# A change to a kernel

A Trainium2 kernel in Tile for eight cores. Each change is traced through the code before it is run; then its result is given, and at the end why.

## The inputs

From the reference program:

~~~python
kernel_name = 'mk_adaln_d1_jaxref_r8_be7687'
~~~

The reference program's inputs, by name, type and shape, before any split over the cores:

~~~text
L0_attn_out: bfloat16 [16, 512, 128]
L0_attn_W_write: bfloat16 [128, 128]
L0_attn_W_read: bfloat16 [128, 128]
L0_attn_decay: bfloat16 [2]
L0_attn_log_alpha: bfloat16 [2]
L0_ffn_router_w: bfloat16 [8, 128]
L0_ffn_w1: bfloat16 [8, 256, 128]
L0_ffn_b1: bfloat16 [8, 256]
L0_ffn_w2: bfloat16 [8, 128, 256]
L0_ffn_b2: bfloat16 [8, 128]
L0_c: bfloat16 [16, 128]
L0_wmod: bfloat16 [128, 768]
~~~

## The kernel

This version passes the check below.

~~~python
import concourse.bass as bass
from concourse import mybir
from concourse.libnrt import PhysicalAddress, logical_to_physical_core_id
from concourse.replica_groups import get_dma_mask_from_physical
ALL = ("core_a", "core_b", "hbm")
BF = mybir.dt.bfloat16
F32 = mybir.dt.float32
ACT = mybir.ActivationFunctionType
ALU = mybir.AluOpType
POOL = mybir.EngineType.Pool
SP = mybir.EngineType.SP
def input_shard_spec():
    return {
        "L0_attn_out": (ALL, None, None),
        "L0_c": (ALL, None),
    }
def _chip(arm):
    base = arm.logical - arm.logical % 8
    phys = [logical_to_physical_core_id(base + r, arm.node_id_4) for r in range(8)]
    return arm.logical % 8, phys
def kernel(tc, ins, outs):
    nc = tc.nc
    out = outs[0]
    x_d = ins["L0_attn_out"]
    groups = [list(range(8))]
    V, A, G_, T = nc.vector, nc.scalar, nc.gpsimd, nc.tensor
    with (
        tc.sbuf_pool(name="const", bufs=1) as cp,
        tc.sbuf_pool(name="work", bufs=2) as wp,
        tc.sbuf_pool(name="hmp", bufs=8) as hp,
        tc.sbuf_pool(name="hsp", bufs=4) as hsp,
        tc.psum_pool(name="acc", bufs=1) as accp,
        tc.psum_pool(name="big", bufs=2) as pp,
        tc.psum_pool(name="mmp", bufs=4) as mp,
        tc.tile_pool(name="dr", bufs=1, space=bass.MemoryType.DRAM) as dp,
    ):
        recv = [dp.tile([7, n, 128], BF, name=f"recv{i}") for i, n in enumerate((512, 256, 256))]
        osb = cp.tile([128, 8, 128], BF, name="osb")
        def ps(name, dt=F32, n=512):
            return pp.tile([128, n], dt, name=name, tag="big")
        def pm(name, dt=F32, n=512):
            return mp.tile([128, n], dt, name=name, tag="mm")
        x = [cp.tile([128, 4, 128], BF, name=f"x{b}") for b in range(2)]
        cst = cp.tile([2, 128], BF, name="cst")
        rwst = cp.tile([8, 128], BF, name="rwst")
        b2st = cp.tile([8, 128], BF, name="b2st")
        b1st = cp.tile([8, 256], BF, name="b1st")
        dec = cp.tile([128, 2], BF, name="dec")
        lal = cp.tile([128, 2], BF, name="lal")
        wmod = cp.tile([128, 768], BF, name="wmod")
        wwr = cp.tile([128, 128], BF, name="wwr")
        wrd = cp.tile([128, 128], BF, name="wrd")
        w1n = cp.tile([128, 8, 2, 128], BF, name="w1n")
        w2n = cp.tile([128, 8, 256], BF, name="w2n")
        w1v = ins["L0_ffn_w1"][:, :, :].rearrange("e (p c) d -> p e c d", c=2)
        w2v = ins["L0_ffn_w2"][:, :, :].rearrange("e h f -> h e f")
        sched = tc.manual_schedule()
        sched.__enter__()
        A.dma_start(out=dec[:], in_=ins["L0_attn_decay"][:].partition_broadcast(128))
        A.dma_start(out=wrd[:], in_=ins["L0_attn_W_read"][:, :])
        A.preload_act_table_set("natural_log_exp_and_others")
        for j in (0, 2):
            nc.sync.dma_start(out=x[0][:, j : j + 2, :], in_=x_d[0, 128 * j : 128 * j + 256, :].rearrange("(j p) d -> p j d", p=128))
        nc.sync.dma_start(out=wmod[:], in_=ins["L0_wmod"][:, :])
        nc.sync.dma_start(out=wwr[:], in_=ins["L0_attn_W_write"][:, :])
        nc.sync.dma_start(out=x[1][:], in_=x_d[1, :, :].rearrange("(j p) d -> p j d", p=128))
        for q in range(2):
            nc.sync.dma_start(out=w1n[:, 4 * q : 4 * q + 4, :, :], in_=w1v[:, 4 * q : 4 * q + 4, :, :])
        for q in range(2):
            nc.sync.dma_start(out=w2n[:, 4 * q : 4 * q + 4, :], in_=w2v[:, 4 * q : 4 * q + 4, :])
        zt = cp.tile([128, 512], BF, name="zt")
        V.memset(zt[:], 0.0)
        ident = cp.tile([128, 128], BF, name="ident")
        V.memset(ident[:], 1.0)
        epsc = cp.tile([128, 1], F32, name="epsc")
        V.memset(epsc[:], 1e-5)
        mhalf = cp.tile([128, 4], F32, name="mhalf")
        V.memset(mhalf[:], -0.5)
        hT = cp.tile([128, 2, 514], BF, name="hT")
        V.memset(hT[:, :, 0:2], 0.0)
        wrT = cp.tile([128, 2, 128], BF, name="wrT")
        V.memset(wrT[:], 0.0)
        ones = cp.tile([128, 128], BF, name="ones")
        V.memset(ones[:], 1.0)
        G_.dma_start(out=cst[:], in_=ins["L0_c"][:, :])
        G_.dma_start(out=lal[:], in_=ins["L0_attn_log_alpha"][:].partition_broadcast(128))
        G_.affine_select(out=ident[:], in_=ident[:], compare_op=ALU.is_equal, fill=0.0, base=0,
                         pattern=[[-1, 128]], channel_multiplier=1)
        diff = cp.tile([128, 128], F32, name="diff")
        G_.iota(diff[:], pattern=[[1, 128]], base=-1, channel_multiplier=-1, allow_small_or_imprecise_dtypes=True)
        kcol = cp.tile([128, 1], F32, name="kcol")
        G_.iota(kcol[:], pattern=[[0, 1]], base=127, channel_multiplier=-1, allow_small_or_imprecise_dtypes=True)
        ramp = cp.tile([128, 384], F32, name="ramp")
        G_.iota(ramp[:], pattern=[[1, 384]], base=0, channel_multiplier=0, allow_small_or_imprecise_dtypes=True)
        with tc.collective(replica_groups=groups, shared_outs=[t[:] for t in recv], sems=3) as cc:
            def warm(k, n=512):
                t = pm("warm")
                for _ in range(k):
                    T.matmul(t[:, 0:n], lhsT=zt[:, 0:128], rhs=zt[:, 0:n], start=True, stop=True)
            nmr = [cp.tile([128, 4], F32, name=f"nmr{b}") for b in range(2)]
            def norm_a(b, src, js):
                for j in js:
                    A.activation(xn[0][b][:, j, :], src[:, j, :], ACT.Identity, scale=rs[0][b][:, j : j + 1], bias=nmr[b][:, j : j + 1])
            def nmr_v(b):
                V.scalar_tensor_tensor(out=nmr[b][:], in0=mv[0][b][:, :, 0], scalar=-1.0, in1=rs[0][b][:], op0=ALU.mult, op1=ALU.mult)
            warm(5)
            st = [[cp.tile([128, 4, 6], F32, name=f"st{k}{b}") for b in range(2)] for k in range(2)]
            mv = [[cp.tile([128, 4, 2], F32, name=f"mv{k}{b}") for b in range(2)] for k in range(2)]
            rs = [[cp.tile([128, 4], F32, name=f"rs{k}{b}") for b in range(2)] for k in range(2)]
            xn = [[cp.tile([128, 4, 128], BF, name=f"xn{k}{b}") for b in range(2)] for k in range(2)]
            def bn(k, b, src, js=range(4)):
                for j in js:
                    V.bn_stats(out=st[k][b][:, j, :], in_=src[:, j, :])
            def aggr(k, b):
                for j in range(4):
                    V.bn_aggr(out=mv[k][b][:, j, :], in_=st[k][b][:, j, :])
            def rstd_ln(k, b):
                A.activation(rs[k][b][:], mv[k][b][:, :, 1], ACT.Ln, bias=epsc[:])
            def rstd_exp(k, b):
                A.activation(rs[k][b][:], rs[k][b][:], ACT.Exp, scale=-0.5)
            def rstd_pool(k, b):
                V.tensor_scalar(out=rs[k][b][:], in0=mv[k][b][:, :, 1], scalar1=1e-5, scalar2=None, op0=ALU.add)
                G_.tensor_tensor(out=rs[k][b][:], in0=rs[k][b][:], in1=mhalf[:], op=ALU.pow)
            def norm(k, b, src, js=range(4), eng=V):
                for j in js:
                    eng.tensor_scalar(out=xn[k][b][:, j, :], in0=src[:, j, :], scalar1=mv[k][b][:, j, 0:1],
                                      scalar2=rs[k][b][:, j : j + 1], op0=ALU.subtract, op1=ALU.mult)
            def trans(k, b):
                tp = ps("tp", BF)
                for j in range(4):
                    T.transpose(tp[:, 128 * j : 128 * j + 128], xn[k][b][:, j, :], ident[:])
                return tp
            edec = cp.tile([128, 2], F32, name="edec")
            nlg = cp.tile([128, 2], F32, name="nlg")
            lg = cp.tile([128, 2], F32, name="lg")
            lgc = cp.tile([128, 1], F32, name="lgc")
            cT = cp.tile([128, 2], F32, name="cT")
            sg = cp.tile([128, 2], F32, name="sg")
            sf = cp.tile([128, 2], F32, name="sf")
            sc = cp.tile([128, 2, 2], BF, name="sc")
            mod = cp.tile([128, 6, 2], F32, name="mod")
            opc = cp.tile([128, 6, 2], F32, name="opc")
            sgn = cp.tile([128, 6, 2], F32, name="sgn")
            clp = cp.tile([128, 6, 2], F32, name="clp")
            gat = cp.tile([128, 6, 2], F32, name="gat")
            al = cp.tile([128, 2], F32, name="al")
            M = cp.tile([128, 2, 128], F32, name="M")
            gp = cp.tile([128, 2], F32, name="gp")
            G = cp.tile([128, 3, 128], BF, name="G")
            dga = cp.tile([128, 2, 128], BF, name="dga")
            dgb = cp.tile([128, 2, 128], BF, name="dgb")
            A0 = cp.tile([128, 2, 128], BF, name="A0")
            Wc = cp.tile([128, 2, 2, 128], BF, name="Wc")
            rwT = cp.tile([128, 8], BF, name="rwT")
            b1T = cp.tile([128, 2, 8], F32, name="b1T")
            gbrow = cp.tile([128, 2, 128], F32, name="gbrow")
            W1T = cp.tile([128, 16, 128], BF, name="W1T")
            W2T = cp.tile([128, 16, 128], BF, name="W2T")
            CB = cp.tile([128, 8, 1024], BF, name="CB")
            h2T = cp.tile([128, 1024], BF, name="h2T")
            x1 = [accp.tile([128, 4, 128], F32, name=f"x1_{b}") for b in range(2)]
            x1s = cp.tile([128, 8, 128], F32, name="x1s")
            def evac(eng, o, i):
                if eng is A:
                    A.copy(o, i)
                else:
                    V.tensor_copy(out=o, in_=i)
            def ln1_out(b, tp):
                if b:
                    V.tensor_scalar(out=hT[:, b, 2:514], in0=tp[:], scalar1=opc[:, 1, b : b + 1], scalar2=mod[:, 0, b : b + 1],
                                    op0=ALU.mult, op1=ALU.add)
                    return
                A.activation(hT[:, b, 2:514], tp[:], ACT.Identity, scale=opc[:, 1, b : b + 1], bias=mod[:, 0, b : b + 1])
            def w_src(which, i):
                return w1n[:, i // 2, i % 2, :] if which == 1 else w2n[:, i // 2, i % 2 :: 2]
            def w_T(which, q, t):
                for i in range(8):
                    T.transpose(t[:, 128 * i : 128 * i + 128], w_src(which, 8 * q + i), ident[:])
            def w_ev(which, q, t, eng, half=None):
                dst = (W1T if which == 1 else W2T)[:, 8 * q : 8 * q + 8, :].rearrange("p a b -> p (a b)")
                sl = slice(0, 1024) if half is None else slice(512 * half, 512 * half + 512)
                evac(eng, dst[:, sl], t[:, sl])
            def build_small(alloc, eng):
                sp = alloc("st2", BF, 32)
                T.transpose(sp[:, 0:8], rwst[:], ident[0:8, 0:8])
                for c in range(2):
                    T.transpose(sp[:, 8 + 8 * c : 16 + 8 * c], b1st[:, c::2], ident[0:8, 0:8])
                evac(eng, rwT[:], sp[:, 0:8])
                evac(eng, b1T[:], sp[:, 8:24].rearrange("p (c k) -> p c k", c=2))
            def build_dgb():
                for b in range(2):
                    V.tensor_scalar(out=dgb[:, b, :], in0=ident[:], scalar1=gat[:, 5, b : b + 1], scalar2=None, op0=ALU.mult)
            gbt = {}
            def gbrow_m():
                gbt[0] = ps("gbp")
                T.matmul(gbt[0][:, 0:256], lhsT=ones[:], rhs=dgb[:].rearrange("p a b -> p (a b)"), start=True, stop=True)
            def gbrow_e():
                V.tensor_copy(out=gbrow[:].rearrange("p a b -> p (a b)"), in_=gbt[0][:, 0:256])
            def H(b, n, sh=0):
                return hT[:, b, 2 - sh + 128 * n : 130 - sh + 128 * n]
            hTg, wkg, vv, SM, Pm = {}, {}, {}, {}, {}
            def a_hTg(b, es=range(3)):
                for e in es:
                    t = wp.tile([128, 3 - e, 128], BF, name=f"hTg{e}")
                    G_.tensor_tensor(out=t[:], in0=hT[:, b, 2 + 128 * (e + 1) : 514].rearrange("p (n c) -> p n c", c=128),
                                     in1=G[:, e : e + 1, :].to_broadcast([128, 3 - e, 128]), op=ALU.mult)
                    hTg[b, e] = t
            wkt, ppt = {}, {}
            def a_wc(b, eng):
                evac(eng, Wc[:, b, :, :].rearrange("p h o -> p (h o)"), wct[b])
            wct = {}
            def a_wkm(b):
                wkt[b] = ps("wkp", F32, 384)
                for n in range(3):
                    T.matmul(wkt[b][:, 128 * n : 128 * n + 128], lhsT=H(b, n, 1), rhs=ident[:], start=(n == 0), stop=(n == 2))
            def a_wke(b):
                wkg[b] = wp.tile([128, 3, 2, 64], BF, name="wkg")
                V.tensor_tensor(out=wkg[b][:], in0=wkt[b][:].rearrange("p (n h d) -> p n h d", n=3, h=2),
                                in1=gp[:].unsqueeze(1).unsqueeze(3).to_broadcast([128, 3, 2, 64]), op=ALU.mult)
            vpt = {}
            def a_vm(b, q):
                if q == 0:
                    vv[b] = wp.tile([128, 4, 2, 128], BF, name="vv")
                vpt[b, q] = pm("vps")
                for n in range(2):
                    T.matmul(vpt[b, q][:, 256 * n : 256 * n + 256], lhsT=H(b, 2 * q + n),
                             rhs=Wc[:, b, :, :].rearrange("p h o -> p (h o)"), start=(n == 0), stop=(n == 1))
            def a_ve(b, eng, q):
                evac(eng, vv[b][:, 2 * q : 2 * q + 2, :, :].rearrange("p a h o -> p (a h o)"), vpt[b, q][:])
            spt = {}
            def a_sm(b):
                SM[b] = wp.tile([128, 2, 4, 128], BF, name="SM")
                spt[b] = [pm("sps")[:] for h in range(2)]
                for h in range(2):
                    a_sm1(b, h)
            def a_sm1(b, h):
                if b:
                    if h == 0:
                        SM[b] = wp.tile([128, 2, 4, 128], BF, name="SM")
                        spt[b] = {}
                    spt[b][h] = ps("sps")[:]
                sl = slice(64 * h, 64 * h + 64)
                for n in range(4):
                    T.matmul(spt[b][h][:, 128 * n : 128 * n + 128], lhsT=H(b, n, 1)[sl], rhs=H(b, n)[sl],
                             start=(n == 0), stop=(n == 3))
            def a_se(b):
                for h in range(2):
                    a_se1(b, h)
            def a_se1(b, h):
                    V.tensor_tensor(out=SM[b][:, h, :, :], in0=spt[b][h].rearrange("p (n c) -> p n c", n=4),
                                    in1=M[:, h : h + 1, :].to_broadcast([128, 4, 128]), op=ALU.mult)
            def a_pm(b):
                Pp = ppt[b] = ps("Pp", F32, 384)
                for n in range(3):
                    for h in range(2):
                        sl = slice(64 * h, 64 * h + 64)
                        T.matmul(Pp[sl, 128 * n : 128 * n + 128], lhsT=wkg[b][:, n, h, :], rhs=vv[b][:, n, h, :],
                                 start=(n == 0), stop=(n == 2))
            def a_pe(b, eng):
                Pm[b] = wp.tile([128, 3, 128], BF, name="Pm")
                evac(eng, Pm[b][:].rearrange("p a b -> p (a b)"), ppt[b][:])
            def a_x1a(b):
                X = x1[b]
                T.matmul(X[:].rearrange("p a b -> p (a b)"), lhsT=ident[:], rhs=x[b][:].rearrange("p a b -> p (a b)"),
                         start=True, stop=False)
                for n in range(4):
                    T.matmul(X[:, n, :], lhsT=H(b, n), rhs=dga[:, b, :], start=False, stop=False)
            def a_x1b(b):
                for h in range(2):
                    for n in range(4):
                        T.matmul(x1[b][:, n, :], lhsT=SM[b][:, h, n, :], rhs=vv[b][:, n, h, :], start=False, stop=False)
            def a_x1c(b):
                for n in range(1, 4):
                    for m in range(n):
                        T.matmul(x1[b][:, n, :], lhsT=hTg[b, n - 1 - m][:, m, :], rhs=Pm[b][:, m, :], start=False,
                                 stop=(n == 3 and m == 2))
            def ln2_out(b, eng, tp):
                o = h2T[:, 512 * b : 512 * b + 512]
                if eng is A:
                    A.activation(o, tp[:], ACT.Identity, scale=opc[:, 4, b : b + 1], bias=mod[:, 3, b : b + 1])
                else:
                    V.tensor_scalar(out=o, in0=tp[:], scalar1=opc[:, 4, b : b + 1], scalar2=mod[:, 3, b : b + 1],
                                    op0=ALU.mult, op1=ALU.add)
            rt = {}
            lpt, upt = {}, {}
            def r_lm(b):
                lp = lpt[b] = ps("lp", F32, 32)
                for n in range(4):
                    o = 512 * b + 128 * n
                    T.matmul(lp[:, 8 * n : 8 * n + 8], lhsT=h2T[:, o : o + 128], rhs=rwT[:], start=(n == 0), stop=(n == 3))
            def r_top(b):
                lg8 = lpt[b][:].rearrange("p (n e) -> p n e", n=4)
                mx = wp.tile([128, 4, 8], F32, name="mx")
                for n in range(4):
                    V.max(out=mx[:, n, :], in_=lg8[:, n, :])
                ms = wp.tile([128, 4, 1], F32, name="ms")
                V.tensor_tensor(out=ms[:], in0=mx[:, :, 0:1], in1=mx[:, :, 1:2], op=ALU.add)
                mk = wp.tile([128, 4, 8], F32, name="mk")
                V.tensor_tensor(out=mk[:], in0=lg8, in1=mx[:, :, 1:2].to_broadcast([128, 4, 8]), op=ALU.is_ge)
                z = wp.tile([128, 4, 8], F32, name="z")
                V.scalar_tensor_tensor(out=z[:], in0=ms[:].to_broadcast([128, 4, 8]), scalar=-0.5, in1=lg8,
                                       op0=ALU.mult, op1=ALU.add)
                th = wp.tile([128, 4, 8], F32, name="th")
                rt[b] = th, mk, z, wp.tile([128, 4, 8], BF, name="u")
            def r_tanh(b):
                th, mk, z, u = rt[b]
                A.activation(th[:], z[:], ACT.Tanh)
            uT = [cp.tile([8, 512], BF, name=f"uT{b}") for b in range(2)]
            def r_u(b):
                th, mk, z, u = rt[b]
                V.scalar_tensor_tensor(out=u[:], in0=th[:], scalar=1.0, in1=mk[:], op0=ALU.add, op1=ALU.mult)
            def r_up(b):
                u = rt[b][3]
                up = upt[b] = ps("up")
                for n in range(4):
                    T.matmul(up[0:8, 128 * n : 128 * n + 128], lhsT=u[:, n, :], rhs=ident[:], start=(n == 0), stop=(n == 3))
            def r_ut(b):
                V.tensor_copy(out=uT[b][:], in_=upt[b][0:8, :])
                for e in range(8):
                    nc.sync.dma_start(out=CB[:, e, 512 * b : 512 * b + 512], in_=uT[b][e : e + 1, :].unsqueeze(1).to_broadcast([1, 128, 512]))
            def y_b2(b):
                for n in range(4):
                    T.matmul(x1[b][:, n, :], lhsT=uT[b][:, 128 * n : 128 * n + 128], rhs=b2st[:], start=(n == 0), stop=False,
                             skip_group_check=True)
            units = [(e, 0, 512) for e in range(8)] + [(e, 512, 512) for e in range(7)] + [(7, 512, 256), (7, 768, 256)]
            steps = []
            for k, (e, t0, tn) in enumerate(units):
                steps += [(k, c, 0, tn) for c in range(2)]
            mt, hmt, hst = {}, {}, {}
            def mm1(s):
                k, c, o0, n = steps[s]
                e, t0, tn = units[k]
                mt[s] = pm("mm")
                if 9 <= s < 9:
                    T.matmul(mt[s][:, 0:256], lhsT=zt[:, 0:128], rhs=zt[:, 0:256], start=True, stop=True)
                for o in range(0, n, 512):
                    w = min(512, n - o)
                    T.matmul(mt[s][:, o : o + w], lhsT=W1T[:, 2 * e + c, :], rhs=h2T[:, t0 + o0 + o : t0 + o0 + o + w],
                             start=True, stop=True)
            def gelu(s):
                k, c, o0, n = steps[s]
                e, t0, tn = units[k]
                if k not in hmt:
                    hmt[k] = hp.tile([128, 2, 512], BF, name="hmid")
                A.activation(hmt[k][:, c, o0 : o0 + n], mt.pop(s)[:, 0:n], ACT.Gelu, bias=b1T[:, c, e : e + 1])
            def gate(k, eng=V, cs=(0, 2), ts=None):
                e, t0, tn = units[k]
                if k not in hst:
                    hst[k] = hsp.tile([128, 2, 512], BF, name="hs")
                a, z = cs
                i, j = ts or (0, tn)
                eng.tensor_tensor(out=hst[k][:, a:z, i:j], in0=hmt[k][:, a:z, i:j],
                                  in1=CB[:, e : e + 1, t0 + i : t0 + j].to_broadcast([128, z - a, j - i]), op=ALU.mult)
            def mm2(k, cs=(0, 1), blks=None):
                e, t0, tn = units[k]
                for c in cs:
                    for blk in blks or range(t0 // 128, (t0 + tn) // 128):
                        o = 128 * blk - t0
                        T.matmul(x1[blk // 4][:, blk % 4, :], lhsT=hst[k][:, c, o : o + 128], rhs=W2T[:, 2 * e + c, :],
                                 start=False, stop=False, skip_group_check=True)
            def finish_rows(b, n0, n1):
                n = n1 - n0
                t = wp.tile([128, 4, 128], F32, name="yt")
                V.tensor_tensor(out=t[:, 0:n, :], in0=x1[b][:, n0:n1, :], in1=gbrow[:, b : b + 1, :].to_broadcast([128, n, 128]),
                                op=ALU.mult)
                V.tensor_tensor(out=osb[:, 4 * b + n0 : 4 * b + n1, :], in0=t[:, 0:n, :], in1=x1s[:, 4 * b + n0 : 4 * b + n1, :],
                                op=ALU.add)
            def send(piece, t0, tn):
                b, o0 = divmod(t0, 512)
                tok = "(j p) d -> p j d"
                src = osb[:, t0 // 128 : (t0 + tn) // 128, :]
                for arm in tc.SwitchCoreId([POOL, SP], n=512):
                    r, phys = _chip(arm)
                    if r == 0:
                        cc.wait_entry_barrier(synchronizes=[recv[piece][:]])
                        total = sum(get_dma_mask_from_physical(phys[k], phys[0]).bit_count() for k in range(1, 8))
                        cc.wait_inc(cc.sems[piece], total, acquire=[recv[piece][:]])
                        nc.sync.dma_start(out=out[2 + b :: 2, o0 : o0 + tn, :], in_=recv[piece][:])
                    else:
                        dst = PhysicalAddress.from_phys(phys[0])
                        cc.remote_dma(recv[piece][r - 1, :, :].rearrange(tok, p=128), src, remote_sem=cc.sems[piece],
                                      pid=dst.pnc, routing_id=dst.rid,
                                      dma_engine_mask=get_dma_mask_from_physical(phys[r], phys[0]))
            wx = x1[1][:].rearrange("p a b -> p (a b)").bitcast(BF)
            A.activation(edec[:], dec[:], ACT.Exp, scale=-1.0)
            stp = ps("stp", BF, 128)
            T.transpose(stp[:, 0:2], cst[:], ident[0:2, 0:2])
            bn(0, 0, x[0], (0, 1))
            V.tensor_copy(out=cT[:], in_=stp[:, 0:2])
            A.activation(sg[:], cT[:], ACT.Exp, scale=-1.0)
            A.activation(nlg[:], edec[:], ACT.Ln, bias=1.0)
            A.activation(sg[:], sg[:], ACT.Ln, bias=1.0)
            bn(0, 0, x[0], (2, 3))
            G_.tensor_scalar(out=lg[:], in0=nlg[:], scalar1=-1.0, scalar2=None, op0=ALU.mult)
            for h in range(2):
                sl = slice(64 * h, 64 * h + 64)
                G_.tensor_scalar(out=lgc[sl, :], in0=nlg[sl, h : h + 1], scalar1=-1.0, scalar2=None, op0=ALU.mult)
            A.activation(al[:], lal[:], ACT.Exp)
            A.activation(sg[:], sg[:], ACT.Exp, scale=-1.0)
            G_.dma_start(out=rwst[:], in_=ins["L0_ffn_router_w"][:, :])
            G_.dma_start(out=b1st[:], in_=ins["L0_ffn_b1"][:, :])
            G_.dma_start(out=b2st[:], in_=ins["L0_ffn_b2"][:, :])
            aggr(0, 0)
            A.activation(gp[:, 0:1], kcol[:], ACT.Exp, scale=lg[:, 0:1])
            rstd_ln(0, 0)
            A.activation(gp[:, 1:2], kcol[:], ACT.Exp, scale=lg[:, 1:2])
            rstd_exp(0, 0)
            warm(1)
            wrp = ps("wrp", BF, 128)
            T.transpose(wrp[:], wrd[:], ident[:])
            V.tensor_tensor(out=sc[:, 0, :], in0=cT[:], in1=sg[:], op=ALU.mult)
            V.tensor_tensor(out=sf[:], in0=cT[:], in1=sg[:], op=ALU.mult)
            V.tensor_scalar(out=wrT[0:64, 0, :], in0=wrp[0:64, :], scalar1=al[0:64, 0:1], scalar2=None, op0=ALU.mult)
            V.tensor_tensor(out=sc[:, 1, :], in0=sf[:], in1=sc[:, 0, :], op=ALU.subtract)
            V.tensor_scalar(out=wrT[64:128, 1, :], in0=wrp[64:128, :], scalar1=al[64:128, 1:2], scalar2=None, op0=ALU.mult)
            nmr_v(0)
            warm(4, 256)
            mps = ps("mps", F32, 24)
            for i in range(6):
                T.matmul(mps[:, 4 * i : 4 * i + 4], lhsT=wmod[:, 128 * i : 128 * i + 128],
                         rhs=sc[:].rearrange("p a b -> p (a b)"), start=(i == 0), stop=(i == 5))
            a0p = ps("a0p", F32, 256)
            for h in range(2):
                T.matmul(a0p[:, 128 * h : 128 * h + 128], lhsT=wrT[:, h, :], rhs=wwr[:], start=(h == 0), stop=(h == 1))
            warm(2, 256)
            norm_a(0, x[0], (3,))
            norm(0, 0, x[0], (0,))
            V.tensor_reduce(out=mod[:], in_=mps[:].rearrange("p (i s b) -> p i b s", i=6, s=2),
                            axis=mybir.AxisListType.X, op=ALU.add)
            norm(0, 0, x[0], (1, 2))
            V.scalar_tensor_tensor(out=clp[:], in0=mod[:], scalar=-1.0, in1=mod[:], op0=ALU.mult, op1=ALU.max)
            V.tensor_scalar(out=sgn[:], in0=mod[:], scalar1=0.0, scalar2=0.5, op0=ALU.is_ge, op1=ALU.subtract)
            V.tensor_scalar(out=opc[:], in0=mod[:], scalar1=1.0, scalar2=None, op0=ALU.add)
            V.scalar_tensor_tensor(out=gat[:], in0=clp[:], scalar=0.25, in1=sgn[:], op0=ALU.max, op1=ALU.mult)
            A.activation(G[:].rearrange("p a b -> p (a b)"), ramp[:], ACT.Exp, scale=lgc[:])
            A.copy(A0[:].rearrange("p h d -> p (h d)"), a0p[:])
            tp0 = trans(0, 0)
            for b in range(2):
                V.tensor_scalar(out=dga[:, b, :], in0=ident[:], scalar1=gat[:, 2, b : b + 1], scalar2=2.0,
                                op0=ALU.mult, op1=ALU.mult)
            def decay_mask(h):
                A.activation(M[:, h, :], diff[:], ACT.Exp, scale=lg[:, h : h + 1])
                G_.affine_select(out=M[:, h, :], in_=M[:, h, :], compare_op=ALU.is_gt, fill=0.0, base=0,
                                 pattern=[[1, 128]], channel_multiplier=-1)
            ln1_out(0, tp0)
            w_T(1, 0, wx)
            for b in range(2):
                wct[b] = pm("wcp")[:, 0:256] if b == 0 else ps("wcp", F32, 256)[:]
                for h in range(2):
                    T.matmul(wct[b][:, 128 * h : 128 * h + 128], lhsT=A0[:, h, :], rhs=dga[:, b, :],
                             start=(h == 0), stop=(h == 1))
            a_hTg(0, (2,))
            decay_mask(0)
            decay_mask(1)
            a_hTg(0, (0, 1))
            a_wc(0, V)
            a_wc(1, A)
            bn(0, 1, x[1], (0,))
            a_wkm(0)
            a_sm(0)
            a_vm(0, 0)
            a_vm(0, 1)
            a_x1a(0)
            a_wke(0)
            a_se(0)
            a_ve(0, A, 0)
            a_ve(0, A, 1)
            w_ev(1, 0, wx, A, 0)
            a_pm(0)
            a_x1b(0)
            a_pe(0, A)
            w_ev(1, 0, wx, A, 1)
            bn(0, 1, x[1], (1, 2, 3))
            aggr(0, 1)
            rstd_ln(0, 1)
            rstd_exp(0, 1)
            a_x1c(0)
            bn(1, 0, x1[0], (0, 1))
            nmr_v(1)
            bn(1, 0, x1[0], (2, 3))
            w1q = pm("w1q", BF, 1024)
            w_T(1, 1, w1q)
            w_T(2, 0, wx)
            aggr(1, 0)
            norm_a(1, x[1], (0,))
            rstd_ln(1, 0)
            rstd_exp(1, 0)
            norm_a(1, x[1], (1, 2))
            A.preload_act_table_set("gelu_and_others")
            norm(0, 1, x[1], (3,))
            w_ev(1, 1, w1q, V, 0)
            build_small(ps, V)
            warm(4)
            tp1 = trans(0, 1)
            norm(1, 0, x1[0])
            w_ev(1, 1, w1q, V, 1)
            tp2 = trans(1, 0)
            ln2_out(0, V, tp2)
            ln1_out(1, tp1)
            a_hTg(1)
            mm1(0)
            r_lm(0)
            a_vm(1, 0)
            mm1(1)
            a_vm(1, 1)
            a_wkm(1)
            mm1(2)
            a_sm1(1, 0)
            a_sm1(1, 1)
            def x1s_ev(b):
                A.copy(x1s[:, 4 * b : 4 * b + 4, :].rearrange("p a b -> p (a b)"), x1[b][:].rearrange("p a b -> p (a b)"))
            def w2q_T():
                ev["w2q"] = ps("w2q", BF, 1024)
                w_T(2, 1, ev["w2q"])
            def own(k):
                A.dma_start(out=out[k // 2, 256 * (k % 2) : 256 * (k % 2) + 256, :].rearrange("(j p) d -> p j d", p=128),
                            in_=osb[:, 2 * k : 2 * k + 2, :])
            def d(f, *a):
                return lambda: f(*a)
            def finish(k):
                piece, b, n0, n1, t0, tn = fin[k]
                finish_rows(b, n0, n1)
                send(piece, t0, tn)
            ev = {
                0: [d(r_top, 0), d(a_wke, 1), d(a_se1, 1, 0), d(a_ve, 1, A, 0)],
                1: [d(r_tanh, 0), d(r_u, 0), lambda: w_ev(2, 0, wx, V), d(a_ve, 1, A, 1), d(r_up, 0), d(r_ut, 0), d(a_pm, 1), d(a_x1a, 1)],
                2: [d(a_pe, 1, V), d(a_se1, 1, 1), d(build_dgb)],
                3: [d(a_x1b, 1)],
                4: [d(a_x1c, 1), d(bn, 1, 1, x1[1]), d(aggr, 1, 1), d(rstd_pool, 1, 1)],
                6: [d(w2q_T), d(gate, 0)],
                7: [lambda: w_ev(2, 1, ev["w2q"], V), d(gate, 1), d(gbrow_m)],
                8: [d(x1s_ev, 1), d(norm, 1, 1, x1s[:, 4:8, :]), d(gbrow_e), d(gate, 2, G_)],
                9: [d(x1s_ev, 0)],
                10: [lambda: ln2_out(1, V, trans(1, 1)), d(y_b2, 0), d(mm2, 0), d(gate, 3)],
                11: [d(r_lm, 1), d(r_top, 1), d(mm2, 1)],
                12: [d(gate, 4), d(mm2, 3), d(gate, 5, G_)],
                13: [d(r_tanh, 1), d(r_u, 1), d(gate, 6)],
                14: [d(r_up, 1), d(r_ut, 1), d(mm2, 4)],
                15: [d(mm2, 2), d(gate, 7)],
                16: [d(mm2, 6)],
                17: [d(mm2, 5)],
                18: [d(mm2, 7), d(y_b2, 1), d(finish, 0)],
                19: [d(gate, 8)],
                20: [d(mm2, 8, (0,)), d(gate, 9)],
                21: [d(mm2, 8, (1,))],
                22: [d(gate, 10), d(mm2, 9, (0,))],
                23: [d(mm2, 9, (1,))],
                24: [d(gate, 11), d(mm2, 10, (0,))],
                25: [d(mm2, 10, (1,))],
                26: [d(gate, 12), d(mm2, 11, (0,))],
                27: [d(mm2, 11, (1,))],
                28: [d(gate, 13), d(mm2, 12, (0,))],
                29: [d(gate, 14, V, (0, 1)), d(mm2, 12, (1,))],
                30: [d(gate, 14, V, (1, 2)), d(mm2, 13, (0,))],
                31: [d(gate, 15), d(mm2, 13, (1,)), d(mm2, 14, (0,))],
                32: [d(gate, 16, V, (0, 1)), d(mm2, 14, (1,), (4, 5)), d(mm2, 15)],
            }
            fin = {0: (0, 0, 0, 4, 0, 512), 1: (1, 1, 0, 2, 512, 256), 2: (2, 1, 2, 4, 768, 256)}
            LA = 3
            for s in range(len(steps)):
                gelu(s)
                if s + LA < len(steps):
                    mm1(s + LA)
                for f in ev.get(s, ()):
                    f()
            gate(16, V, (1, 2))
            mm2(14, (1,), (6, 7))
            mm2(16)
            finish_rows(1, 0, 2)
            send(*fin[1][0::4], fin[1][5])
            finish_rows(1, 2, 4)
            send(*fin[2][0::4], fin[2][5])
            for k in range(4):
                own(k)
            sched.__exit__(None, None, None)
~~~

## The check

Each version is built for the chip and then run in the instruction-level simulator with its race detector on. The run must end, and the outputs must be finite and agree with the reference within bounds. A version can fail by a data race, a semaphore race, a deadlock, NaN or inf, wrong values, a read of memory that it has not written, or a refusal by the build. The simulator fills memory that was never written with NaN and refuses most reads of bytes that still belong to an earlier tile. Tile gives a tile its slot at its first write; tiles of one tag take their slots in the order in which the code first writes them, while other ready work may be reordered; a deadlock over slots is found when the kernel is built.

## Change 1, to the kernel above

~~~diff
--- before.py
+++ after.py
@@ -250,7 +250,7 @@
                     V.tensor_tensor(out=SM[b][:, h, :, :], in0=spt[b][h].rearrange("p (n c) -> p n c", n=4),
                                     in1=M[:, h : h + 1, :].to_broadcast([128, 4, 128]), op=ALU.mult)
             def a_pm(b):
-                Pp = ppt[b] = ps("Pp", F32, 384)
+                Pp = ppt[b] = (pm if b else ps)("Pp", F32, 384)
                 for n in range(3):
                     for h in range(2):
                         sl = slice(64 * h, 64 * h + 64)
@@ -487,6 +487,7 @@
             rstd_exp(1, 0)
             norm_a(1, x[1], (1, 2))
             A.preload_act_table_set("gelu_and_others")
+            w_ev(2, 0, wx, A)
             norm(0, 1, x[1], (3,))
             w_ev(1, 1, w1q, V, 0)
             build_small(ps, V)
@@ -501,9 +502,9 @@
             mm1(0)
             r_lm(0)
             a_vm(1, 0)
+            a_wkm(1)
             mm1(1)
             a_vm(1, 1)
-            a_wkm(1)
             mm1(2)
             a_sm1(1, 0)
             a_sm1(1, 1)
@@ -523,37 +524,39 @@
                 send(piece, t0, tn)
             ev = {
                 0: [d(r_top, 0), d(a_wke, 1), d(a_se1, 1, 0), d(a_ve, 1, A, 0)],
-                1: [d(r_tanh, 0), d(r_u, 0), lambda: w_ev(2, 0, wx, V), d(a_ve, 1, A, 1), d(r_up, 0), d(r_ut, 0), d(a_pm, 1), d(a_x1a, 1)],
-                2: [d(a_pe, 1, V), d(a_se1, 1, 1), d(build_dgb)],
-                3: [d(a_x1b, 1)],
-                4: [d(a_x1c, 1), d(bn, 1, 1, x1[1]), d(aggr, 1, 1), d(rstd_pool, 1, 1)],
-                6: [d(w2q_T), d(gate, 0)],
-                7: [lambda: w_ev(2, 1, ev["w2q"], V), d(gate, 1), d(gbrow_m)],
-                8: [d(x1s_ev, 1), d(norm, 1, 1, x1s[:, 4:8, :]), d(gbrow_e), d(gate, 2, G_)],
-                9: [d(x1s_ev, 0)],
-                10: [lambda: ln2_out(1, V, trans(1, 1)), d(y_b2, 0), d(mm2, 0), d(gate, 3)],
-                11: [d(r_lm, 1), d(r_top, 1), d(mm2, 1)],
-                12: [d(gate, 4), d(mm2, 3), d(gate, 5, G_)],
-                13: [d(r_tanh, 1), d(r_u, 1), d(gate, 6)],
-                14: [d(r_up, 1), d(r_ut, 1), d(mm2, 4)],
-                15: [d(mm2, 2), d(gate, 7)],
-                16: [d(mm2, 6)],
+                1: [d(r_tanh, 0), d(r_u, 0), d(a_ve, 1, A, 1), d(a_se1, 1, 1), d(a_pm, 1), d(r_up, 0),
+                    d(a_pe, 1, V), d(r_ut, 0), d(a_x1a, 1)],
+                2: [d(a_x1b, 1)],
+                3: [d(a_x1c, 1), d(bn, 1, 1, x1[1]), d(aggr, 1, 1), d(rstd_pool, 1, 1)],
+                4: [d(w2q_T), d(build_dgb)],
+                5: [lambda: w_ev(2, 1, ev["w2q"], V)],
+                6: [d(x1s_ev, 1), d(gbrow_m)],
+                7: [d(gbrow_e), d(norm, 1, 1, x1s[:, 4:8, :]), d(gate, 0)],
+                8: [d(x1s_ev, 0), d(gate, 2, G_), lambda: ln2_out(1, V, trans(1, 1)), d(gate, 1)],
+                9: [d(y_b2, 0), d(mm2, 0), d(r_lm, 1)],
+                10: [d(r_top, 1)],
+                11: [d(mm2, 1)],
+                12: [d(r_tanh, 1), d(r_u, 1), d(gate, 3), d(gate, 5, G_), d(mm2, 2)],
+                13: [d(r_up, 1), d(r_ut, 1)],
+                14: [d(mm2, 3), d(gate, 4)],
+                15: [d(mm2, 4), d(gate, 6)],
+                16: [d(mm2, 6), d(gate, 7)],
                 17: [d(mm2, 5)],
-                18: [d(mm2, 7), d(y_b2, 1), d(finish, 0)],
-                19: [d(gate, 8)],
-                20: [d(mm2, 8, (0,)), d(gate, 9)],
-                21: [d(mm2, 8, (1,))],
-                22: [d(gate, 10), d(mm2, 9, (0,))],
+                18: [d(mm2, 7)],
+                19: [d(gate, 8), d(y_b2, 1)],
+                20: [d(finish_rows, 0, 0, 2), d(gate, 9), d(mm2, 8, (0,))],
+                21: [d(finish_rows, 0, 2, 4), lambda: send(0, 0, 512), d(mm2, 8, (1,)), d(gate, 10)],
+                22: [d(mm2, 9, (0,)), d(gate, 11)],
                 23: [d(mm2, 9, (1,))],
-                24: [d(gate, 11), d(mm2, 10, (0,))],
-                25: [d(mm2, 10, (1,))],
-                26: [d(gate, 12), d(mm2, 11, (0,))],
-                27: [d(mm2, 11, (1,))],
-                28: [d(gate, 13), d(mm2, 12, (0,))],
-                29: [d(gate, 14, V, (0, 1)), d(mm2, 12, (1,))],
-                30: [d(gate, 14, V, (1, 2)), d(mm2, 13, (0,))],
-                31: [d(gate, 15), d(mm2, 13, (1,)), d(mm2, 14, (0,))],
-                32: [d(gate, 16, V, (0, 1)), d(mm2, 14, (1,), (4, 5)), d(mm2, 15)],
+                24: [d(mm2, 10, (0,))],
+                25: [d(mm2, 10, (1,)), d(mm2, 11, (0,))],
+                26: [d(mm2, 11, (1,)), d(gate, 12)],
+                27: [d(mm2, 12, (0,))],
+                28: [d(mm2, 12, (1,)), d(gate, 13)],
+                29: [d(mm2, 13, (0,))],
+                30: [d(mm2, 13, (1,)), d(gate, 14)],
+                31: [d(mm2, 14, (0,)), d(gate, 15)],
+                32: [d(mm2, 14, (1,)), d(mm2, 15), d(gate, 16, V, (0, 1))],
             }
             fin = {0: (0, 0, 0, 4, 0, 512), 1: (1, 1, 0, 2, 512, 256), 2: (2, 1, 2, 4, 768, 256)}
             LA = 3
@@ -564,7 +567,6 @@
                 for f in ev.get(s, ()):
                     f()
             gate(16, V, (1, 2))
-            mm2(14, (1,), (6, 7))
             mm2(16)
             finish_rows(1, 0, 2)
             send(*fin[1][0::4], fin[1][5])
~~~

### Trace

1. The diff, hunk by hunk.
 - `a_pm`: for b=1 the `Pp` tile moves from tag "big" (2 slots) to tag "mm" (4 slots). Its shape stays [128, 384] F32, 1536 bytes in one bank.
 - A new `w_ev(2, 0, wx, A)` after the gelu preload copies bank `x1[1]` (through `wx`) into `W2T[:, 0:8]`. The V copy at s=1 is removed.
 - `a_wkm(1)` (tag "big") moves ahead of `mm1(1)`.
 - The `ev` table is rewritten. It touches tags "big", "mm", "hmid" (8) and "hs" (4), the accumulators `x1[0]` and `x1[1]`, and `CB`, `gbrow`, `x1s`. `finish(0)` is split into two `finish_rows` calls and one `send`.
 - The tail loses `mm2(14, (1,), (6, 7))`; s=32 now does all blocks.

2. New evacuation of `wx`. Is it after its producer and before the bank is reused? `w_T(2, 0, wx)` stands above it, and it writes eight 128-column bf16 transposes, 2048 bytes. The next writer of `x1[1]` is `a_x1a(1)` at s=1, whose `start=True` matmul Tile orders behind the read because it is the same tile. ScalarE may read PSUM and write SBUF. `W2T[:, 0:8]` is first read by `mm2(0)` at s=9. This closes.

3. "mm" slots around `a_pm(1)`. First-write order is mt0, v0, mt1, v1, mt2, mt3, mt4, Pp, mt5. mt2 needs mt0 gone (`gelu(0)`); mt3 needs v0 gone (`a_ve(1, A, 0)`); mt4 needs `gelu(1)`; Pp needs v1 gone (`a_ve(1, A, 1)`). ScalarE's order is gelu 0, `a_ve` 0, gelu 1, `r_tanh(0)`, `a_ve` 1, gelu 2. `r_tanh(0)` waits for `r_top(0)`, which waits only for `r_lm(0)`, earlier on TensorE. mt5 then takes the slot freed by `gelu(2)`. Does any wait point back? None does, so there is no cycle here.

4. "big" slots. The order is lp0, wkp1, sps0, sps1, up, w2q, gbp, tp, lp1. sps0 and sps1 wait for `r_top(0)` and `a_wke(1)`, the first two V items at s=0. `up` waits for `a_se1(1, 0)`, also at s=0, and for `r_u(0)`. At s=1 V runs `r_u(0)`, `a_se1(1, 1)`, `a_pe(1)`, `r_ut(0)`; TensorE runs `a_pm(1)` and then `r_up(0)`. `a_pe` needs `a_pm`, and `r_ut` needs `r_up`: the orders agree. w2q is evacuated at s=5, gbp at s=7, tp at s=8. No cycle.

5. Accumulators. `x1[1]` takes `a_x1a` at s=1, `a_x1b` at s=2 and `a_x1c` at s=3. `SM[1]` is complete at s=1 through both `a_se1` calls, and `Pm[1]` through `a_pe`. `x1s_ev(1)` reads at s=6, and `y_b2(1)` restarts the bank at s=19, ahead of `mm2(8)` at s=20. For `x1[0]`: `x1s_ev(0)` at s=8, `y_b2(0)` at s=9, mm2 0 to 7 by s=18, `finish_rows` at s=20 and 21. The Trainium skill says a first matmul with the clearing flag clears the bits of the whole bank in its quadrants. `y_b2` uses `start=(n == 0)` only, so later columns overwrite and the mm2 calls then add. This closes.

6. Second half of tokens. `norm(1, 1, ...)` at s=7 follows `rstd_pool` (s=3) and `x1s_ev(1)` (s=6). `ln2_out(1, ...)` is at s=8. `mm1(16)`, the first unit with t0=512, is issued at s=13. `r_ut(1)` at s=13 fills `CB` before `gate(8)` at s=19. `gbrow_m` (s=6) follows `build_dgb` (s=4), and `gbrow_e` (s=7) precedes `finish_rows`. All closed.

7. "hs" slots. First writes are 0, 2, 1, 3, 5, 4, 6, 7, 8 and on. `gate(5)` is the fifth and needs `mm2(0)` (s=9); `gate(4)` needs `mm2(1)` (s=11); `gate(6)` needs `mm2(2)` (s=12); `gate(7)` needs `mm2(3)` (s=14, after `gate(3)` at s=12). No wait needs a later gate, so no deadlock here.

8. Each gate against its gelus. `gate(k)` with the default `cs=(0, 2)` reads `hmt[k][:, 0:2, 0:tn]`. Unit k gives steps 2k (c=0) and 2k+1 (c=1), since `steps += [(k, c, 0, tn) for c in range(2)]`. The loop calls `gelu(s)` first, then the events of s, so a full gate of unit k needs s of at least 2k+1.
 - 0 at 7 (needs 1), 2 at 8 (5), 1 at 8 (3), 3 at 12 (7), 5 at 12 (11), 4 at 14 (9), 6 at 15 (13), 7 at 16 (15): good.
 - 8 at 19 (17), 9 at 20 (19), 10 at 21 (21): good, the last with nothing to spare.
 - 11 at 22: needs 23. Not met.
 - 12 at 26 (25), 13 at 28 (27), 14 at 30 (29), 15 at 31 (31): good. `gate(16, V, (0, 1))` at 32 needs only c=0, step 32: good. Its c=1 half is in the tail, after step 33.

9. The exception followed. At s=22 `gelu(22)` has k=11, c=0, n=512. It creates `hmt[11]` and writes `[:, 0, 0:512]`. Then `mm1(25)` and `mm2(9, (0,))` are traced, and `gate(11)` reads `hmt[11][:, 0:2, 0:512]`. Could Tile still order `gelu(23)` first? Tile takes dependencies from access history in traced order. `gelu(23)` is traced at s=23, so it becomes a write after a read and waits for the gate. No line before s=22 writes `[:, 1, :]` of this tile.

10. What those bytes hold. The tile is the twelfth of tag "hmid" with `bufs=8`, so its slot belonged to an earlier hmid tile. The c=1 half, 1024 bytes per partition, was written under that earlier tile and not under this one. The simulator refuses such a read. It is not a deadlock: the gate waits only for `gelu(22)` and an "hs" slot.

11. Tail. `mm2(14, (1,))` at s=32 covers blocks 4 to 7 after the full `gate(14)` at s=30, so the removed line is replaced. `send(0, 0, 512)` follows both `finish_rows` calls of b=0 and uses the same piece and range as before.

12. Weighing. Slot orders, PSUM restarts and the moved evacuation close. The one fault is `gate(11)` one step too early, and it occurs on every schedule because the traced order makes the read precede the write. The build has no cycle to find and the tile owns a slot, so the failure should come in the simulator as a read of bytes this tile has not written; stale finite values would be the weaker alternative.

Verdict before the run: it reads memory that it has not written, or goes out of bounds (chance of passing: 3 in 100).

### Result

The version read memory that it had not written, or went out of bounds.

~~~text
concourse.bass_interp.WorkerFailure: Worker process crashed during simulation: 1 (exit code 1), 2 (exit code 1), 3 (exit code 1), 4 (exit code 1), 5 (exit code 1), 6 (exit code 1), 7 (exit code 1), 8 (exit code 1)
Worker 1 raised RuntimeError: Attempt to read data for sbuf tensor hmid_1461 (id: 129) accessed memory that's potentially conflicting with
- hmid_607 (line 344, id: 102)
(The other workers' errors are in this exception's `raised`, and on stderr.)
~~~

## Trying a fix

Step 8 found it and step 9 followed it: hmid_1461 is likely hmt[11], read by gate(11) at s=22 before gelu(23) writes its c=1 half. hmid_607 is the tile whose bytes remain there, as step 10 foresaw; line 344 and id 102 belong to it, id 129 to hmid_1461.

~~~diff
--- before.py
+++ after.py
@@ -547,6 +547,6 @@
                 20: [d(finish_rows, 0, 0, 2), d(gate, 9), d(mm2, 8, (0,))],
                 21: [d(finish_rows, 0, 2, 4), lambda: send(0, 0, 512), d(mm2, 8, (1,)), d(gate, 10)],
-                22: [d(mm2, 9, (0,)), d(gate, 11)],
-                23: [d(mm2, 9, (1,))],
+                22: [d(mm2, 9, (0,))],
+                23: [d(mm2, 9, (1,)), d(gate, 11)],
                 24: [d(mm2, 10, (0,))],
                 25: [d(mm2, 10, (1,)), d(mm2, 11, (0,))],
~~~

At s=23 both gelu(22) and gelu(23) are traced before gate(11), so both halves of its tile are written. The first mm2 of unit 11 is at s=25, two steps later. The "hs" order is unchanged, and tiles 8 to 11 fill the four slots after mm2(7) at s=18. Every other gate meets its gelus. What remains is a fault that the crash hid, in the reordered accumulators or the send at s=21; none shows in the code. Chance of passing: 92 in 100.

The patched version passed the check.

The pass confirms that the early `gate(11)` was the only fault the check meets here, and bears out the "likely" match of `hmid_1461` to `hmt[11]`; the patched version was not run on a chip. The patch cures the fault and adds no order beyond the need: s=23 is the earliest step that follows both gelus. It gives up only the change's placement of this gate at s=22. No other gate needs mending.

## Why change 1 failed

The deciding rule, that the simulator refuses most reads of bytes that still belong to an earlier tile, comes from the check's description, and the message shows it for this read. Before the change `d(gate, 11)` stood at s=24, one step after `gelu(23)`, so both halves were written.

By the code a chip would be harmed too (not run): the gate would multiply an older unit's finite GELU values into unit 11's c=1 half, and `mm2(11, (1,))` would add wrong sums.

The trace in hindsight. The forecast before the run was right. Step 8 decided it by setting each gate's step against 2k+1, and steps 9 and 10 carried it to the stale half of a reused slot. Those deciding steps hold, but the word "only" in step 10 is too strong: `gate(11)` also waits for the `CB` rows that `r_ut(1)` fills by DMA at s=13, a wait that closes as well. The result settles the form of the failure left open in step 12: a refused read, not finite wrong values. The patched version differs from the failing one only in where `gate(11)` stands, so the slot orders of steps 3, 4 and 7 and the accumulator restarts of step 5 hold in the simulator.

To carry over. When consumers are moved earlier in a hand-written step table, compare each one's step with the step of the last producer of every half it reads, here 2k+1 for a full gate of unit k, since Tile will order a later-traced write after the read.
